# A change to a kernel

A Trainium2 kernel in raw Bass. Each change is traced through the code before it is run; then its result is given, and at the end why.

## The inputs

From the reference program:

~~~python
kernel_name = 'mk_perceiver_d1_seqx_r4_7b4057'
~~~

The reference program's inputs, by name, type and shape:

~~~text
x: float32 [32, 64, 512]
ctx_2048: float32 [32, 256, 512]
L0_xattn_wq: float32 [512, 512]
L0_xattn_bq: float32 [512]
L0_xattn_wkv: float32 [1024, 512]
L0_xattn_bkv: float32 [1024]
L0_xattn_wp: float32 [512, 512]
L0_xattn_bp: float32 [512]
L0_attn_norm_w: float32 [512]
L0_attn_in_proj_w: float32 [2048, 512]
L0_attn_conv_w: float32 [1024, 1, 4]
L0_attn_conv_b: float32 [1024]
L0_attn_x_proj_w: float32 [33, 1024]
L0_attn_dt_w: float32 [1024, 1]
L0_attn_dt_b: float32 [1024]
L0_attn_A_log: float32 [1024, 16]
L0_attn_D_param: float32 [1024]
L0_attn_out_proj_w: float32 [512, 1024]
L0_ffn_w1: float32 [2048, 512]
L0_ffn_g1: float32 [512]
L0_ffn_w2: float32 [2048, 512]
L0_ffn_g2: float32 [512]
L0_ffn_w3: float32 [512, 2048]
L0_ffn_g3: float32 [2048]
~~~

## The kernel

This version passes the check below. Parts that the changes do not touch are left out, as marked.

~~~python
from contextlib import ExitStack
import concourse.bass as bass
# ... lines 3 to 8 stand in the diff
P = 128
D = 512
B, L, LC = 32, 64, 256
NT = B * L
H, DH = 16, 32
DI = 1024
NS = 16
KC = 4
F = 2048
DC = D // P
U = NT // P
BU = P // L
CU = BU * LC
BLK = BU * DC
ROUND = 1.5 * 2.0 ** 23
class Chain:
    def __init__(self, eng, sem):
        self.eng, self.sem, self.base, self.n = eng, sem, 0, 0
    def link(self, ins):
        self.n += 1
        ins.then_inc(self.sem, 1)
        self.eng.wait_ge(self.sem, self.base + self.n)
    def enter(self, i, per):
        self.before, self.per = self.base + self.n, per
        self.base, self.n = self.before + i * per, 0
# ... lines 34 to 39 stand in the diff
    c["identb"] = ctx.enter_context(nc.sbuf_tensor("identb", [P, P], BF16))
    c["ones"] = ctx.enter_context(nc.sbuf_tensor("ones", [P, P], F32))
    c["mhalf"] = ctx.enter_context(nc.sbuf_tensor("mhalf", [P, 32], F32))
    c["rounder"] = ctx.enter_context(nc.sbuf_tensor("rounder", [P, 2], F32))
    zeroed = ctx.enter_context(nc.semaphore("zeroed"))
    made = ctx.enter_context(nc.semaphore("made"))
    with nc.Block() as block:
        @block.gpsimd
        def _(pool):
            pool.memset(c["ident"][:], 0.0).then_inc(zeroed, 1)
            pool.memset(c["ones"][:], 1.0)
            pool.memset(c["mhalf"][:], -0.5)
            pool.memset(c["rounder"][:, 0:1], ROUND)
            pool.memset(c["rounder"][:, 1:2], -ROUND)
# ... lines 54 to 57 left out
        def _(dve):
            dve.wait_ge(made, 1)
            dve.tensor_copy(c["identb"][:], c["ident"][:])
    return c
def xattn(nc, io, c, xres, statsout, w):
    with ExitStack() as ctx:
        def sb(name, shape, dt=F32):
# ... lines 65 to 71 stand in the diff
        wscale = sb("wscale", [P, 2, DC])
        winv = sb("winv", [P, 2, DC])
        cols = sb("cols", [P, 2 * DC])
# ... lines 75 to 83 stand in the diff
        mv = sb("mv", [P, U, 2])
        veps = sb("veps", [P, U])
        rstd = sb("rstd", [P, U])
        xn = sb("xn", [P, D])
        xint = sb("xint", [P, D], BF16)
        xmax, sx, isx = sb("xmax", [P, 1]), sb("sx", [P, 1]), sb("isx", [P, 1])
        sdiag = sb("sdiag", [P, P])
        sxB = sb("sxB", [P, P])
        xintT = sb("xintT", [P, DC, P], BF16)
        qT = sb("qT", [P, DC, P])
# ... lines 94 to 105 stand in the diff
        psO = ctx.enter_context(nc.psum_tensor("psO", [P, 2, 512], F32))
# ... lines 107 to 116 stand in the diff
        wsc_made = sem("wsc_made")
        xint_made, xint_turned, xintT_made = sem("xint_made"), sem("xint_turned"), sem("xintT_made")
        sdiag_made, sx_spread, sxB_made = sem("sdiag_made"), sem("sx_spread"), sem("sxB_made")
        q_done, qT_made, qblk_made = sem("q_done"), sem("qT_made"), sem("qblk_made")
        kv_done, kv_made = sem("kv_done"), sem("kv_made")
        s_done, max_made, exp_made = sem("s_done"), sem("max_made"), sem("exp_made")
        p_turned, probT_made, o_done = sem("p_turned"), sem("probT_made"), sem("o_done")
        on_made, oint_made, oint_turned = sem("on_made"), sem("oint_made"), sem("oint_turned")
        ointT_made, out_done, out_read = sem("ointT_made"), sem("out_done"), sem("out_read")
        SETUP_TURNS = 2 * DC + 1
        FIRST, LAST = 0, U - 1
        block = ctx.enter_context(nc.Block())
# ... lines 129 to 157 stand in the diff
            def spread_q(u, p, second):
                pool.wait_ge(qT_made, u + 1)
                if second:
                    pool.wait_ge(s_done, BLK * (u - 1))
                pool.sem_inc(pool_turns, 1)
                for j in range(4):
                    r = slice(DH * j, DH * j + DH)
                    ins = pool.tensor_copy(qblk[p][r, :, :, j, :], qT[r, :, :].rearrange("p c (b t) -> p c b t", b=BU))
                ins.then_inc(qblk_made, 1)
            spread_q(0, 0, False)
# ... lines 168 to 190 stand in the diff
            for k in range(DC):
                ins = dve.tensor_scalar(xn[:, k * P:(k + 1) * P], c["ident"][:], wscale[:, 1, k:k + 1], None, ALU.mult)
            ins.then_inc(wsc_made, 1)
            for u in range(U):
                if u % 4 == 0:
                    dve.wait_ge(x_in[u // 4], 16)
                link(dve.bn_stats(stats[:, u, :], xres[:, u, :]))
# ... lines 198 to 200 left out
            dve.wait_ge(w_turned, 2 * DC + 1)
            def quantise(row, scratch_max, s, inv, out):
                link(dve.tensor_reduce(scratch_max[:], row[:], AX.X, ALU.max, apply_absolute_value=True))
                link(dve.tensor_scalar(s[:], scratch_max[:], 1.0 / 127.0, 1e-8, ALU.mult, ALU.max))
                link(dve.reciprocal(inv[:], s[:]))
                link(dve.tensor_scalar(row[:], row[:], inv[:, 0:1], ROUND, ALU.mult, ALU.add))
                link(dve.tensor_scalar(row[:], row[:], ROUND + 127.0, ROUND - 127.0, ALU.min, ALU.max))
                return dve.tensor_scalar(out[:], row[:], ROUND, None, ALU.subtract)
            def prepare(u, first=False):
                link(dve.tensor_scalar(xn[:], xres[:, bass.ds(u, 1), :].rearrange("p a d -> p (a d)"),
                                       mv[:, bass.ds(u, 1), 0], rstd[:, bass.ds(u, 1)], ALU.subtract, ALU.mult))
                quantise(xn, xmax, sx, isx, xint).then_inc(xint_made, 1)
# ... lines 213 to 215 left out
            def queries(u, first=False):
                dve.wait_ge(q_done, u + 1)
                dve.wait_ge(sxB_made, u + 1)
                if not first:
                    dve.wait_ge(qblk_made, u)
                for k in range(DC):
                    ins = dve.scalar_tensor_tensor(qT[:, k, :], psQ[:, k, :], swq[:, k:k + 1], sxB[:],
                                                   ALU.mult, ALU.mult)
                link(ins)
                dve.tensor_tensor(qT[:], qT[:], bqs[:].unsqueeze(2).to_broadcast([P, DC, P]), ALU.add).then_inc(qT_made, 1)
            def maxima(u, i):
                dve.wait_ge(s_done, u * BLK + i + 1)
                if not (type(u) is int and u * BLK + i < 2):
# ... lines 229 to 243 stand in the diff
                dve.wait_ge(out_done, u + 1)
                dve.scalar_tensor_tensor(proj[:], psM[:], so[:, 0:1], swpB[:], ALU.mult, ALU.mult).then_inc(out_read, 1)
                dve.wait_ge(out_read, u + 1 + 1)
                link(dve.tensor_tensor(proj[:], proj[:], bpB[:], ALU.add))
                xu = xres[:, bass.ds(u, 1), :].rearrange("p a d -> p (a d)")
                link(dve.tensor_tensor(xu, xu, proj[:], ALU.add))
                dve.sem_inc(dve_turns, 1)
                dve.bn_stats(statsout[:, bass.ds(u, 1), :].rearrange("p a d -> p (a d)"), xu)
            def unit(u, before=True, after=True):
                for i in range(BLK):
                    if i < BLK - 1:
                        maxima(u, i + 1)
                    elif after:
# ... lines 257 to 264 stand in the diff
                        residual(u - 1)
            prepare(0, True)
            queries(0, True)
# ... lines 268 to 290 stand in the diff
                    act.wait_ge(o_done, (u - 1) * BLK)
                if k < DC:
                    ins = act.activation(kT[p][:, k, :], psK[:, k % 2, :], ACT.Identity, bias=cols[:, DC + k:DC + k + 1])
                else:
                    ins = act.copy(val[p][:, k - DC, :, 0:DH], psK[:, k % 2, :].rearrange("p (h e) -> p h e", e=DH))
                ins.then_inc(kv_made, 1)
            def xintT_out(u):
                act.wait_ge(xint_turned, u + 1)
                act.copy(xintT[:], psMb).then_inc(xintT_made, 1)
            def sx_out(u, first=False):
# ... lines 301 to 303 left out
                act.copy(sxB[:], psM[:, 0:P]).then_inc(sxB_made, 1)
            def ointT_out(u):
                act.wait_ge(oint_turned, u + 1)
                act.copy(ointT[:], psMb).then_inc(ointT_made, 1)
            def exps(u, i):
                n = u * BLK + i
                act.wait_ge(max_made, n + 1)
                if not (type(n) is int and n < 2):
# ... lines 312 to 316 left out
            def probT_out(u, i):
                n = u * BLK + i
                act.wait_ge(p_turned, n + 1)
                if not (type(n) is int and n < 2):
                    act.wait_ge(o_done, n - 1)
                act.copy(probT[:, i % 2].rearrange("p k t -> p (k t)"), psT[:]).then_inc(probT_made, 1)
            def unit(u, p, before=True, after=True):
                for i in range(BLK):
                    if i < BLK - 1:
# ... lines 326 to 328 left out
                    if after:
                        kv_out(u + 1, i, 1 - p, first=type(u) is int and u == 0)
                    probT_out(u, i)
                    if i == 1 and after:
                        xintT_out(u + 1)
                    if i == 2 and before:
# ... lines 335 to 344 stand in the diff
                for p in range(2):
                    unit(2 * i + 1 + p, 1 - p)
            unit(U - 1, 1, after=False)
# ... lines 348 to 367 stand in the diff
                    pe.wait_ge(qT_made, u)
                    if not (type(u) is int and u < 3):
                        pe.wait_ge(out_read, u - 2 + 1)
                for m in range(DC):
                    ins = pe.transpose(psMb[:, m, :], xint[:, m * P:(m + 1) * P], c["identb"][:])
                ins.then_inc(xint_turned, 1)
            def spread_sx(u, after_oint):
# ... lines 375 to 378 left out
                pe.matmul(psM[:, 0:P], c["ones"][:], sdiag[:], start=True, stop=True).then_inc(sx_spread, 1)
            def project_q(u):
                pe.wait_ge(sxB_made, u + 1)
                for k in range(DC):
                    for m in range(DC):
                        ins = pe.matmul(psQ[:, k, :], wT[0][:, m, k * P:(k + 1) * P], xintT[:, m, :],
                                        start=(m == 0), stop=(m == DC - 1))
# ... lines 386 to 400 stand in the diff
                b, k = i // DC, i % DC
                if i == 0:
                    pe.wait_ge(qblk_made, u + 1)
                    pe.wait_ge(kv_made, u * BLK + DC)
                if not (type(n) is int and n < 2):
                    pe.wait_ge(exp_made, n - 1)
                for j in range(2):
                    ins = pe.matmul(psS[:, i % 2, j * LC:(j + 1) * LC],
                                    qblk[p][:, k, b, 2 * j:2 * j + 2, :].rearrange("p h t -> p (h t)"),
                                    kT[p][:, k, b * LC:(b + 1) * LC], start=True, stop=True)
                ins.then_inc(s_done, 1)
            def turn_p(u, i):
                n = u * BLK + i
                pe.wait_ge(exp_made, n + 1)
                if not (type(n) is int and n < 1):
# ... lines 416 to 419 left out
                                           prob[:, i % 2, j, m * P:(m + 1) * P], c["ident"][:])
                ins.then_inc(p_turned, 1)
            def values(u, i, p, first=False):
                n = u * BLK + i
                b, k = i // DC, i % DC
# ... lines 425 to 439 stand in the diff
                for m in range(DC):
                    ins = pe.transpose(psMb[:, m, :], oint[:, m * P:(m + 1) * P], c["identb"][:])
                ins.then_inc(oint_turned, 1)
            def project_o(u):
                pe.wait_ge(ointT_made, u + 1)
                for m in range(DC):
                    ins = pe.matmul(psM[:], ointT[:, m, :], wT[1][:, m, :], start=(m == 0), stop=(m == DC - 1))
                ins.then_inc(out_done, 1)
            def unit(u, p, before=True, after=True):
                zero = type(u) is int and u == 0
                for i in range(BLK):
                    if i < BLK - 1:
# ... lines 452 to 454 left out
                    if after:
                        project_kv(u + 1, i, 1 - p)
# ... lines 457 to 459 left out
                    elif before:
                        values(u - 1, BLK - 1, 1 - p)
                    if i == 1 and after:
                        turn_x(u + 1)
                    if i == 2 and before:
# ... lines 465 to 469 left out
                    if i == 3 and after:
                        spread_sx(u + 1, before)
                    if i == 4 and after:
                        project_q(u + 1)
                    if i == 6 and before:
# ... lines 475 to 487 stand in the diff
                for p in range(2):
                    unit(2 * i + 1 + p, 1 - p)
            unit(U - 1, 1, after=False)
            values(U - 1, BLK - 1, 1)
            pe.wait_ge(out_read, U - 1 + 1)
# ... lines 493 to 495 left out
BG = TG // L
NG = NT // TG
EC = DI // P
NQ = 4
SLOTS = EC * NS // NQ
# ... lines 501 to 506 left out
EARLY = 4
HALF = [slice(0, EARLY), slice(EARLY, EC)]
TILES = [t[1:] for t in sorted([(t, "x", k) for k, t in enumerate(XSLOT)] + [(t, "z", k) for k, t in enumerate(ZSLOT)])]
PLACE = {tile: n % 4 for n, tile in enumerate(TILES)}
BEFORE = {tile: (TILES[n - 4], n < 4) for n, tile in enumerate(TILES)}
def mamba_tensors(nc, ctx):
# ... lines 513 to 525 stand in the diff
def mamba(nc, io, c, xres, statsin, statsout, w):
    with ExitStack() as ctx:
        def sb(name, shape, dt=F32):
            return ctx.enter_context(nc.sbuf_tensor(name, shape, dt))
        def sem(name):
            return ctx.enter_context(nc.semaphore(name))
        vec = w["vec"]
        normw = vec[:, 0:DC]
        tap = vec[:, DC:DC + EC * KC].rearrange("p (c k) -> p c k", k=KC)
        conv_b, dt_w, dt_b, skip = (vec[:, DC + EC * (KC + n):DC + EC * (KC + n + 1)] for n in range(4))
        decay = sb("decay", [P, EC, NS])
# ... lines 537 to 539 left out
        yr = sb("yr", [P, 2, D])
        xnT = sb("xnT", [P, DC, TG])
        xpad = sb("xpad", [P, 2, BG, L + KC - 1])
        cv = sb("cv", [P, 4, TG])
        thx, thz = sb("thx", [P, 2, TG]), sb("thz", [P, 2, TG])
        uT = [sb(f"uT{p}", [P, EC, TG]) for p in range(2)]
        zs = sb("zs", [P, EC, TG])
        dtT, duT = sb("dtT", [P, EC, TG]), sb("duT", [P, EC, TG])
        xss = sb("xss", [2 * NS + 1, TG])
        dtrow = sb("dtrow", [P, TG])
        bc = sb("bc", [P, 2, NS, TG])
        dA = sb("dA", [P, 2, NQ, BG, L])
        hs = sb("hs", [P, 4, NQ, TG])
        ssm = nc.dram_tensor("ssm_rows", (2 * NS + 1, TG), F32, kind="Internal").ap()
# ... lines 554 to 557 left out
        psO = ctx.enter_context(nc.psum_tensor("psO2", [P, 512], F32))
        dchain, achain, dve_turns = sem("dve_chain2"), sem("act_chain2"), sem("dve_turns2")
        sums_made, powers_made, zeros_made, aexp_made, ready = (sem(n) for n in (
            "sums_made", "powers_made", "zeros_made", "aexp_made", "ready"))
        yr_made, y_turned, xnT_made = sem("yr_made"), sem("y_turned"), sem("xnT_made")
        xt_done, zt_done, xp_done, ns_done, out_done = (sem(n) for n in (
            "xt_done", "zt_done", "xp_done", "ns_done", "out2_done"))
        xpad_made, xth_made, zth_made, xss_made, soft_made, dA_made = (sem(n) for n in (
            "xpad_made", "xth_made", "zth_made", "xss_made", "soft_made", "dA_made"))
        conv_made, u_made, zs_made, zraw_made, dt_made, scan_made, hc_made, gate_made, out_read = (sem(n) for n in (
            "conv_made", "u_made", "zs_made", "zraw_made", "dt_made", "scan_made", "hc_made", "gate_made", "out2_read"))
        du_made, dbu_made = sem("du_made"), sem("dbu_made")
        ssm_out, dtrow_in, turns = sem("ssm_out"), sem("dtrow_in"), sem("turns")
        bc_in = [sem(f"bc_in{q}") for q in range(4)]
        block = ctx.enter_context(nc.Block())
        @block.sync
        def _(sp):
            def wait(s, value):
                sp.wait_ge(s, value)
                sp.sem_inc(turns, 1)
            def rows(g, first=False):
# ... lines 579 to 582 left out
                sp.dma_start(ssm, xss[:]).then_inc(ssm_out, 16)
# ... lines 584 to 586 left out
                sp.dma_start(dtrow[:], ssm[2 * NS].partition_broadcast(P)).then_inc(dtrow_in, 16)
                for q in range(4):
# ... lines 589 to 592 left out
                    for n in range(2):
                        r = n * NS + q * NQ
                        sp.dma_start(bc[:, n, q * NQ:(q + 1) * NQ, :], ssm[r:r + NQ, :].partition_broadcast(P)).then_inc(bc_in[q], 16)
            rows(0, True)
            with sp.Fori(1, NG) as g:
                rows(g)
        @block.gpsimd
        def _(pool):
# ... lines 601 to 606 left out
            def drive(g, s, p):
# ... lines 608 to 612 left out
                if not (type(g) is int and g == 0 and s < 4):
                    pool.wait_ge(ns_done, SLOTS * g + s - 3)
                pool.tensor_tensor(hs[:, s % 4], duT[:, s // 4, :].unsqueeze(1).to_broadcast([P, NQ, TG]),
                                   bc[:, 0, q * NQ:(q + 1) * NQ, :], ALU.mult).then_inc(dbu_made, 1)
            def inputs(g, half, p):
                r = HALF[half]
                pool.wait_ge(dt_made, 2 * g + half + 1)
                pool.wait_ge(u_made, EC * (g + 1))
# ... lines 621 to 635 left out
        def _(dve):
            ch = Chain(dve, dchain)
            link = ch.link
# ... lines 639 to 643 left out
            dve.sem_inc(sums_made, 1)
            for k in range(DC):
                dve.tensor_scalar(w["win"][:, k, :], w["win"][:, k, :], normw[:, k:k + 1], None, ALU.mult)
            dve.tensor_scalar(vec[:, DC:DC + EC * (KC + 1)], vec[:, DC:DC + EC * (KC + 1)], 0.5, None, ALU.mult)
# ... lines 648 to 654 left out
            dve.sem_inc(sums_made, 1)
# ... lines 656 to 660 left out
            def norm(g, first=False):
                if not first:
                    dve.wait_ge(y_turned, 2 * g)
                for a in range(2):
                    x = xres[:, bass.ds(2 * g + a, 1), :].rearrange("p a d -> p (a d)")
                    v = bass.ds(2 * g + a, 1)
                    dve.tensor_scalar(yr[:, a, :], x, mv[:, v, 0], rr[:, v], ALU.subtract, ALU.mult).then_inc(yr_made, 1)
                    dve.tensor_scalar(x, x, gain[:, v], shift[:, v], ALU.mult, ALU.subtract)
            def convolve(g, k):
                dve.wait_ge(xpad_made, EC * g + k + 1)
                acc = cv[:, k % 4, :].rearrange("p (b t) -> p b t", b=BG)
                for t in range(KC - 1):
                    ins = dve.scalar_tensor_tensor(acc, xpad[:, k % 2, :, t:t + L], tap[:, k, t:t + 1], acc, ALU.mult, ALU.add)
# ... lines 674 to 676 left out
            def finish_u(g, k, p, first=False):
                dve.wait_ge(xth_made, EC * g + k + 1)
# ... lines 679 to 681 left out
            def finish_z(g, k):
                dve.wait_ge(zth_made, EC * g + k + 1)
                if not (type(g) is int and g == 0):
                    dve.wait_ge(gate_made, EC * (g - 1) + k + 1)
                dve.scalar_tensor_tensor(zs[:, k, :], thz[:, k % 2, :], 1.0, psP[:, PLACE["z", k], 0:TG], ALU.add, ALU.mult).then_inc(zs_made, 1)
            def dt_raw(g, half):
                dve.wait_ge(dtrow_in, 16 * g + 16)
                for k in range(EC)[HALF[half]]:
# ... lines 690 to 711 left out
            def residual(g, a):
                dve.wait_ge(out_done, 2 * g + a + 1)
                v = bass.ds(2 * g + a, 1)
                x = xres[:, v, :].rearrange("p a d -> p (a d)")
                dve.tensor_tensor(x, x, psO[:], ALU.add).then_inc(out_read, 1)
                dve.wait_ge(out_read, 2 * g + a + 1)
                dve.sem_inc(dve_turns, 1)
                dve.bn_stats(statsout[:, v, :].rearrange("p a d -> p (a d)"), x)
            def prepare(g, s, p):
                first = type(g) is int and g < 2
                if s == 0:
                    norm(g, type(g) is int and g == 0)
# ... lines 724 to 733 left out
            def group(g, p, before=True, after=True):
                for s in range(SLOTS):
# ... lines 736 to 740 left out
                    if s == 1 and before:
                        gate(g - 1, EC - 1, 1 - p)
# ... lines 743 to 745 left out
                    if before and s in (6, 9):
# ... lines 747 to 752 left out
            group(0, 0, before=False)
            with dve.Fori(0, NG // 2 - 1) as i:
                ch.enter(i, 2 * 24)
                for p in (1, 0):
                    group(2 * i + 2 - p, p)
            ch.leave(NG // 2 - 1)
            group(NG - 1, 1, after=False)
            gate(NG - 1, EC - 1, 1)
# ... lines 761 to 763 left out
        def _(act):
            ch = Chain(act, achain)
# ... lines 766 to 769 left out
            def decays(g, s, p):
                if s in (0, 4 * EARLY):
                    act.wait_ge(dt_made, 2 * g + 1 + s // (4 * EARLY))
                if not (type(g) is int and g == 0 and s < 2):
                    act.wait_ge(scan_made, SLOTS * g + s - 1)
                k = s // 4
                d = dtT[:, k, :].rearrange("p (b t) -> p b t", b=BG)[:, :, 1:L]
                for n in range(NQ):
                    m = s % 4 * NQ + n
                    ins = act.activation(dA[:, s % 2, n, :, 1:L], d, ACT.Exp, scale=decay[:, k, m:m + 1])
                ins.then_inc(dA_made, 1)
            def soften(g, half, part):
                r = HALF[half]
                if part == 0:
                    act.wait_ge(zraw_made, 2 * g + half + 1)
                    if not (type(g) is int and g == 0):
                        act.wait_ge(dbu_made, SLOTS * g - (1 - half) * 4 * (EC - EARLY))
                    ch.link(act.activation(duT[:, r, :], dtT[:, r, :], ACT.Abs))
                if part == 1:
                    ch.link(act.activation(duT[:, r, :], duT[:, r, :], ACT.Exp, scale=-1.0))
                if part == 2:
                    act.activation(duT[:, r, :], duT[:, r, :], ACT.Ln, bias=1.0).then_inc(soft_made, 1)
            def prepare(g, s, p):
                zero = type(g) is int and g == 0
                t = s - LAG
                if t in TSLOT:
                    a = TSLOT.index(t)
                    act.wait_ge(y_turned, 2 * g + a + 1)
                    act.copy(xnT[:, :, a * P:(a + 1) * P], psT[:].rearrange("p (c t) -> p c t", c=DC)).then_inc(xnT_made, 1)
                if t in XSLOT:
                    k = XSLOT.index(t)
                    act.wait_ge(xt_done, EC * g + k + 1)
                    if k > 1 or not zero:
                        act.wait_ge(conv_made, EC * g + k - 1)
                    if k > 3 or not zero:
                        act.wait_ge(u_made, EC * g + k - 3)
                    src = psP[:, PLACE["x", k], 0:TG]
                    act.copy(xpad[:, k % 2, :, KC - 1:], src.rearrange("p (b t) -> p b t", b=BG))
                    act.activation(cv[:, k % 4, :], src, ACT.Identity, bias=conv_b[:, k:k + 1],
                                   scale=tap[:, k, KC - 1:KC]).then_inc(xpad_made, 1)
                if t - 2 in XSLOT:
                    k = XSLOT.index(t - 2)
                    act.wait_ge(conv_made, EC * g + k + 1)
                    if k > 1 or not zero:
                        act.wait_ge(u_made, EC * g + k - 1)
                    act.activation(thx[:, k % 2, :], cv[:, k % 4, :], ACT.Tanh).then_inc(xth_made, 1)
                if t in ZSLOT:
                    k = ZSLOT.index(t)
                    act.wait_ge(zt_done, EC * g + k + 1)
                    if k > 1 or not zero:
                        act.wait_ge(zs_made, EC * g + k - 1)
                    act.activation(thz[:, k % 2, :], psP[:, PLACE["z", k], 0:TG], ACT.Tanh, scale=0.5).then_inc(zth_made, 1)
                if t == SSLOT:
# ... lines 823 to 825 left out
                    act.copy(xss[:], psX[0:2 * NS + 1, 0:TG]).then_inc(xss_made, 1)
# ... lines 827 to 849 left out
        def _(pe):
            def add_states(g, s):
                pe.wait_ge(hc_made, SLOTS * g + s + 1)
                k = s // 4
                if s % 4 == 0 and not (type(g) is int and g == 0 and k < 2):
                    pe.wait_ge(gate_made, EC * g + k - 1)
# ... lines 856 to 859 left out
            def project_out(g, a, part, p):
                if part == 0:
                    pe.wait_ge(gate_made, EC * (g + 1))
# ... lines 863 to 869 left out
            def prepare(g, s, p):
# ... lines 871 to 881 left out
                for kind, slots, done in (("x", XSLOT, xt_done), ("z", ZSLOT, zt_done)):
                    if s in slots:
# ... lines 884 to 887 left out
                        if not (zero and back):
                            pe.wait_ge(xpad_made if was == "x" else zs_made, EC * (g - back) + m + 1)
# ... lines 890 to 894 left out
                if s == SSLOT:
                    pe.wait_ge(u_made, EC * (g + 1))
# ... lines 897 to 925 left out
def ffn_weights(nc, io, c, wb, coef):
    with ExitStack() as ctx:
        def sb(name, shape, dt=F32):
            return ctx.enter_context(nc.sbuf_tensor(name, shape, dt))
        def sem(name):
            return ctx.enter_context(nc.semaphore(name))
# ... lines 932 to 934 left out
        w_in = [sem(f"w{j}_in") for j in range(3)]
        summed, spread, mean_made, tanh_made, ln_made, chain, wb_made = (sem(n) for n in (
# ... lines 937 to 939 left out
        with nc.Block() as block:
            @block.sync
            def _(sp):
                for j, n in enumerate((DC, DC, HK)):
                    sp.dma_start(raw[j][:].rearrange("p (c k) -> p c k", c=n),
                                 io[f"w{j + 1}"].rearrange("(c p) k -> p c k", p=P)).then_inc(w_in[j], 16)
            @block.vector
            def _(dve):
                link = Chain(dve, chain).link
                for j in range(3):
                    dve.wait_ge(w_in[j], 16)
                    dve.tensor_reduce(sums[:, j:j + 1], raw[j][:], AX.X, ALU.add, apply_absolute_value=True).then_inc(summed, 1)
                    dve.wait_ge(spread, j + 1)
                    dve.tensor_scalar(mean[:, j:j + 1], psW[:, j:j + 1], 1.0 / (F * D), None, ALU.mult).then_inc(mean_made, 1)
                    dve.wait_ge(mean_made, 2 * j + 1)
                    link(dve.tensor_scalar(inv[:, j:j + 1], mean[:, j:j + 1], EPS_W, None, ALU.add))
                    dve.reciprocal(inv[:, j:j + 1], inv[:, j:j + 1]).then_inc(mean_made, 1)
# ... lines 957 to 968 left out
            def _(pe):
                for j in range(3):
# ... lines 971 to 973 left out
                    pe.matmul(psW[:, j:j + 1], c["ones"][:], sums[:, j:j + 1], start=True, stop=True).then_inc(spread, 1)
# ... lines 975 to 981 left out
def ffn(nc, io, c, xres, statsin, wb, coef):
    with ExitStack() as ctx:
        def sb(name, shape, dt=F32):
            return ctx.enter_context(nc.sbuf_tensor(name, shape, dt))
        def sem(name):
            return ctx.enter_context(nc.semaphore(name))
# ... lines 988 to 1010 left out
        g_in, chain = sem("g_in"), sem("dve_chain3")
        sums_made, powers_made = sem("sums3_made"), sem("powers3_made")
        yr_made, ga1_made, ga2_made, isa_made, aint_made, aclip_made, a_turned, aT_made = (sem(n) for n in (
            "yr3_made", "ga1_made", "ga2_made", "isa_made", "aint_made", "aclip_made", "a_turned", "aT_made"))
        g_done, u_done, th_made, h_made, sq_made, hg_made, hmax_made = (sem(n) for n in (
            "g_done", "u3_done", "th3_made", "h_made", "sq_made", "hg_made", "hmax_made"))
        sq_summed, rh_made, ish_made, hint_made, hclip_made, h_turned, hT_made = (sem(n) for n in (
            "sq_summed", "rh_made", "ish_made", "hint_made", "hclip_made", "h_turned", "hT_made"))
        d_done, row_made, stored, kk_made = sem("d_done"), sem("row_made"), sem("stored"), sem("kk_made")
        block = ctx.enter_context(nc.Block())
        @block.sync
        def _(sp):
            for t, name in ((gB[0], "g1"), (gB[1], "g2"), (g3B, "g3")):
                sp.dma_start(t[:], io[name].partition_broadcast(P)).then_inc(g_in, 16)
            out = io["out"].rearrange("(u p) d -> u p d", p=P)
            with sp.Fori(0, U) as u:
                sp.wait_ge(row_made, u + 1)
                sp.dma_start(out[bass.ds(u, 1)].rearrange("a p d -> (a p) d"), row[:]).then_inc(stored, 16)
            sp.wait_ge(stored, 16 * U)
# ... lines 1030 to 1060 left out
        def _(dve):
            ch = Chain(dve, chain)
# ... lines 1063 to 1074 left out
            def prepare(u, first=False):
# ... lines 1076 to 1078 left out
                dve.tensor_scalar(yr[:], xres[:, v, :].rearrange("p a d -> p (a d)"), mv[:, v, 0], rr[:, v],
                                  ALU.subtract, ALU.mult).then_inc(yr_made, 1)
# ... lines 1081 to 1085 left out
            def scale_inputs(u, first=False):
# ... lines 1087 to 1089 left out
                dve.reciprocal(isa[:], sa[:]).then_inc(isa_made, 1)
            def clip_inputs(u):
                for j in range(2):
                    dve.wait_ge(aint_made, 2 * u + j + 1)
                    dve.tensor_scalar(qa[:, j, :], qa[:, j, :], ROUND + 127.0, ROUND - 128.0, ALU.min, ALU.max).then_inc(aclip_made, 1)
# ... lines 1095 to 1110 left out
            def hidden_max(u, s):
                dve.wait_ge(hg_made, HC * u + s + 1)
                dve.tensor_reduce(hmax[:, s:s + 1], hg[:, 512 * s:512 * s + 512], AX.X, ALU.max,
                                  apply_absolute_value=True).then_inc(hmax_made, 1)
# ... lines 1115 to 1126 left out
            def clip_hidden(u):
                dve.wait_ge(hint_made, u + 1)
                dve.tensor_scalar(qh[:], qh[:], ROUND + 127.0, ROUND - 128.0, ALU.min, ALU.max).then_inc(hclip_made, 1)
# ... lines 1130 to 1330 left out
def program(nc, io, phases=3):
# ... lines 1332 to 1344 left out
def kernel(**inputs):
# ... lines 1346 to 1370 left out
    arrays, io = {}, {}
    for name, v in laid.items():
        arrays["in_" + name] = np.ascontiguousarray(v)
        io[name] = nc.dram_tensor("in_" + name, v.shape, mybir.dt.from_np(v.dtype), kind="ExternalInput").ap()
    io["out"] = nc.dram_tensor("out_x", (NT, D), F32, kind="ExternalOutput").ap()
# ... lines 1376 to 1378 left out
~~~

## The check

Each version is built for the chip and then run in the instruction-level simulator with its race detector on. The run must end, and the outputs must be finite and agree with the reference within bounds. A version can fail by a data race, a semaphore race, a deadlock, NaN or inf, wrong values, a read of memory that it has not written, or a refusal by the build. The simulator fills memory that was never written with NaN and refuses most reads of bytes that still belong to an earlier tile. The race detector takes semaphore waits and drains, with what follows from them, as order. Queue order serves between TensorE's matmuls and transposes, except in the row-tile case below; on another engine it does not order a compute instruction's write after an earlier compute instruction's read, whatever the distance. It also counts as data races, when nothing orders them, two engines on one PSUM bank and 32-partition quadrant, reads included; two matmuls from different row tiles of one tiling mode into one bank and quadrant; and two Pool instructions in which different Q7 cores both read or both write the same 16 partitions, the cores being counted from each operand's start partition. A wait on an engine's compute instruction covers its earlier compute instructions. Most reads of SBUF or PSUM bytes last written under another tensor's name are refused, padding included.

## Change 1, to the kernel above

~~~diff
--- before.py
+++ after.py
@@ -3,6 +3,7 @@
 from concourse import mybir
 F32 = mybir.dt.float32
 BF16 = mybir.dt.bfloat16
+F32R = mybir.dt.float32r
 ALU = mybir.AluOpType
 ACT = mybir.ActivationFunctionType
 AX = mybir.AxisListType
@@ -34,6 +35,8 @@
     def leave(self, turns):
         assert self.n == self.per, (self.n, self.per)
         self.base, self.n = self.before + turns * self.per, 0
+def next_place(nc):
+    return -(-nc.sbuf_base // 32) * 32
 def constants(nc, ctx):
     c = {}
     c["ident"] = ctx.enter_context(nc.sbuf_tensor("ident", [P, P], F32))
@@ -65,7 +68,11 @@
             return ctx.enter_context(nc.sbuf_tensor(name, shape, dt))
         def sem(name):
             return ctx.enter_context(nc.semaphore(name))
-        wkvT = sb("wkvT", [P, DC, 2 * D])
+        def at(name, shape, offset):
+            return nc.alloc_sbuf_tensor_at(name, shape, F32, offset=offset)[:]
+        WKV_BYTES = DC * 2 * D * 4
+        wkv_hi = at("wkv_hi", [P, DC, 2 * D], w["win_at"])
+        wkv_lo, wkv_raw = (at(n, [P, DC, 2 * D], w["win_at"] + WKV_BYTES) for n in ("wkv_lo", "wkv_raw"))
         wint = [sb("wq_int", [P, DC, D], BF16), sb("wp_int", [P, DC, D], BF16)]
         wT = [sb("wqT", [P, DC, D], BF16), sb("wpT", [P, DC, D], BF16)]
         wmax = sb("wmax", [P, 2, DC])
@@ -75,9 +82,13 @@
         bqs = sb("bqs", [P, DC])
         swq = sb("swq", [P, DC])
         bvB, bpB, swpB = sb("bvB", [P, D]), sb("bpB", [P, D]), sb("swpB", [P, D])
-        ctxT = [sb(f"ctxT{p}", [P, DC, CU]) for p in range(2)]
+        ctx_hi = [sb(f"ctx_hi{p}", [P, DC, CU])[:] for p in range(2)]
+        ctx_at = next_place(nc)
+        sb("ctx_area", [P, 2, DC, CU])
+        ctx_lo, ctx_raw = ([at(f"{n}{p}", [P, DC, CU], ctx_at + p * DC * CU * 4) for p in range(2)]
+                           for n in ("ctx_lo", "ctx_raw"))
         kT = [sb(f"kT{p}", [P, DC, CU]) for p in range(2)]
-        wnat = kT
+        wnat = [w["wout"][:, DC * n:DC * n + DC, :] for n in range(2)]
         val = [sb(f"val{p}", [P, CU // P, H, DH + 1]) for p in range(2)]
         qblk = [sb(f"qblk{p}", [P, DC, BU, 4, L]) for p in range(2)]
         stats = sb("stats", [P, U, 6])
@@ -94,12 +105,12 @@
         nmax = sb("nmax", [P, 2, 2])
         prob = sb("prob", [P, 2, 2, LC])
         probT = sb("probT", [P, 2, 4, P])
-        rden = sb("rden", [P, H])
+        rden = sb("rden", [P, 2, 2, DC])
         on = sb("on", [P, D])
         omax, so, iso = sb("omax", [P, 1]), sb("so", [P, 1]), sb("iso", [P, 1])
         oint = sb("oint", [P, D], BF16)
         ointT = sb("ointT", [P, DC, P], BF16)
-        proj = on
+        proj = xn
         psK = ctx.enter_context(nc.psum_tensor("psK", [P, 2, 512], F32))
         psS = ctx.enter_context(nc.psum_tensor("psS", [P, 2, 512], F32))
         psT = ctx.enter_context(nc.psum_tensor("psT", [P, 512], F32))
@@ -107,10 +118,12 @@
         psM = ctx.enter_context(nc.psum_tensor("psM", [P, 512], F32))
         psMb = psM[:, 0:256].bitcast(BF16).rearrange("p (c t) -> p c t", c=DC)
         psQ = psM[:, :].rearrange("p (c t) -> p c t", c=DC)
-        o_heads = psO[:, :, 0:8 * (DH + 1)].rearrange("p k (h e) -> p k h e", e=DH + 1)
+        pair_w = 2 * (DH + 1)
+        o_pairs = psO[:, :, 0:DC * pair_w].rearrange("p k (q e) -> p k q e", e=pair_w)
         x_in = [sem(f"x_in{i}") for i in range(4)]
         wnat_in, vec_in, wkv_in = sem("wnat_in"), sem("vec_in"), sem("wkv_in")
         ctx_in = [sem("ctx_in0"), sem("ctx_in1")]
+        ctx_hi_made, ctx_split, wkv_hi_made, wkv_split = (sem(n) for n in ("ctx_hi_made", "ctx_split", "wkv_hi_made", "wkv_split"))
         dchain, pool_turns, dve_turns = sem("dve_chain"), sem("pool_turns"), sem("dve_turns")
         veps_made, rstd_made, prefilled = sem("veps_made"), sem("rstd_made"), sem("prefilled")
         wint_made, w_turned, wT_made = sem("wint_made"), sem("w_turned"), sem("wT_made")
@@ -129,29 +142,43 @@
         @block.sync
         def _(sp):
             xs = io["x"].rearrange("(u p) d -> p u d", p=P)
+            wkv = io["wkvT"].rearrange("(c p) k -> p c k", p=P)
+            def load_first(p):
+                sp.dma_start(ctx_raw[p], io["ctxT"][p]).then_inc(ctx_in[p], 16)
+            load_first(0)
+            sp.dma_start(wkv_raw[:, :, 0:D], wkv[:, :, 0:D]).then_inc(wkv_in, 16)
+            sp.dma_start(cols[:], io["qk_bias"]).then_inc(vec_in, 16)
+            for n, name in enumerate(("wq", "wp")):
+                sp.dma_start(wnat[n], io[name].rearrange("(c p) k -> p c k", p=P)).then_inc(wnat_in, 16)
+            sp.dma_start(wkv_raw[:, :, D:2 * D], wkv[:, :, D:2 * D]).then_inc(wkv_in, 16)
             for i in range(4):
                 sp.dma_start(xres[:, 4 * i:4 * i + 4, :], xs[:, 4 * i:4 * i + 4, :]).then_inc(x_in[i], 16)
-                if i == 0:
-                    for n, name in enumerate(("wq", "wp")):
-                        sp.dma_start(wnat[n][:], io[name].rearrange("(c p) k -> p c k", p=P)).then_inc(wnat_in, 16)
-                    sp.dma_start(cols[:], io["qk_bias"]).then_inc(vec_in, 16)
-                    sp.dma_start(bvB[:], io["bv"].partition_broadcast(P)).then_inc(vec_in, 16)
-                    sp.dma_start(bpB[:], io["bp"].partition_broadcast(P)).then_inc(vec_in, 16)
-                    sp.dma_start(wkvT[:], io["wkvT"].rearrange("(c p) k -> p c k", p=P)).then_inc(wkv_in, 16)
-                    for p in range(2):
-                        sp.dma_start(ctxT[p][:], io["ctxT"][p]).then_inc(ctx_in[p], 16)
+            sp.dma_start(bvB[:], io["bv"].partition_broadcast(P)).then_inc(vec_in, 16)
+            sp.dma_start(bpB[:], io["bp"].partition_broadcast(P)).then_inc(vec_in, 16)
+            load_first(1)
+            sp.wait_ge(wint_made, 2)
             load_mamba(sp, io, w)
             def load(u, p):
                 sp.wait_ge(kv_done, (u - 1) * BLK)
-                sp.dma_start(ctxT[p][:], io["ctxT"][bass.ds(u, 1)].rearrange("a p c t -> (a p) c t")).then_inc(ctx_in[p], 16)
+                sp.dma_start(ctx_raw[p], io["ctxT"][bass.ds(u, 1)].rearrange("a p c t -> (a p) c t")).then_inc(ctx_in[p], 16)
             with sp.Fori(1, U // 2) as i:
                 for p in range(2):
                     load(2 * i + p, p)
+            sp.wait_ge(kv_done, U * BLK)
+            load_win(sp, io, w)
         @block.gpsimd
         def _(pool):
+            def split_ctx(u, p):
+                pool.wait_ge(ctx_in[p], (u - p) * 8 + 16)
+                pool.sem_inc(pool_turns, 1)
+                pool.tensor_copy(ctx_hi[p].bitcast(F32R), ctx_raw[p]).then_inc(ctx_hi_made, 1)
+                pool.wait_ge(ctx_hi_made, u + 1)
+                pool.tensor_tensor(ctx_lo[p].bitcast(F32R), ctx_raw[p], ctx_hi[p], ALU.subtract).then_inc(ctx_split, 1)
+            split_ctx(0, 0)
             for p in range(2):
                 pool.memset(qblk[p][:], 0.0).then_inc(prefilled, 1)
                 pool.memset(val[p][:, :, :, DH:DH + 1], 1.0).then_inc(prefilled, 1)
+            split_ctx(1, 1)
             pool.wait_ge(veps_made, 1)
             pool.tensor_tensor(rstd[:], veps[:], c["mhalf"][:, 0:U], ALU.pow).then_inc(rstd_made, 1)
             pool.wait_ge(prefilled, 4)
@@ -168,23 +195,32 @@
             spread_q(1, 1, False)
             with pool.Fori(1, U // 2) as i:
                 for p in range(2):
+                    split_ctx(2 * i + p, p)
                     spread_q(2 * i + p, p, True)
         @block.vector
         def _(dve):
             ch = Chain(dve, dchain)
             link = ch.link
             dve.sem_inc(out_read, 1)
+            def split_wkv(n):
+                dve.wait_ge(wkv_hi_made, n + 1)
+                part = slice(n * D, n * D + D)
+                dve.tensor_tensor(wkv_lo[:, :, part].bitcast(F32R), wkv_raw[:, :, part], wkv_hi[:, :, part],
+                                  ALU.subtract).then_inc(wkv_split, 1)
+            split_wkv(0)
             dve.wait_ge(wnat_in, 32)
             for n in range(2):
-                link(dve.tensor_reduce(wmax[:, n, :], wnat[n][:], AX.X, ALU.max, apply_absolute_value=True))
+                link(dve.tensor_reduce(wmax[:, n, :], wnat[n], AX.X, ALU.max, apply_absolute_value=True))
             link(dve.tensor_scalar(wscale[:], wmax[:], 1.0 / 127.0, 1e-8, ALU.mult, ALU.max))
             link(dve.reciprocal(winv[:], wscale[:]))
             for n in range(2):
                 for k in range(DC):
                     w = wnat[n][:, k, :]
                     link(dve.tensor_scalar(w, w, winv[:, n, k:k + 1], ROUND, ALU.mult, ALU.add))
-                link(dve.tensor_scalar(wnat[n][:], wnat[n][:], ROUND + 127.0, ROUND - 127.0, ALU.min, ALU.max))
-                dve.tensor_scalar(wint[n][:], wnat[n][:], ROUND, None, ALU.subtract).then_inc(wint_made, 1)
+                link(dve.tensor_scalar(wnat[n], wnat[n], ROUND + 127.0, ROUND - 127.0, ALU.min, ALU.max))
+                dve.tensor_scalar(wint[n][:], wnat[n], ROUND, None, ALU.subtract).then_inc(wint_made, 1)
+                if n == 0:
+                    split_wkv(1)
             dve.wait_ge(vec_in, 48)
             dve.tensor_scalar(swq[:], wscale[:, 0, :], DH ** -0.5, None, ALU.mult).then_inc(wsc_made, 1)
             dve.tensor_scalar(bqs[:], cols[:, 0:DC], DH ** -0.5, None, ALU.mult).then_inc(wsc_made, 1)
@@ -229,15 +265,21 @@
                     dve.wait_ge(exp_made, u * BLK + i - 1)
                 dve.tensor_reduce(nmax[:, i % 2, :], psS[:, i % 2, :].rearrange("p (h k) -> p h k", h=2), AX.X,
                                   ALU.max, negate=True).then_inc(max_made, 1)
-            def normalise(u, first=False):
-                dve.wait_ge(o_done, (u + 1) * BLK)
-                link(dve.reciprocal(rden[:].rearrange("p (k h) -> p k h", k=2), o_heads[:, :, :, DH]))
-                for k in range(2):
-                    ins = dve.tensor_tensor(on[:, 256 * k:256 * k + 256].rearrange("p (h e) -> p h e", e=DH),
-                                            o_heads[:, k, :, 0:DH],
-                                            rden[:, 8 * k:8 * k + 8].unsqueeze(2).to_broadcast([P, 8, DH]), ALU.mult)
+            def evacuate(u, b):
+                dve.wait_ge(o_done, u * BLK + (b + 1) * DC)
+                for hp in range(2):
+                    r, e = slice(L * hp, L * hp + L), hp * (DH + 1)
+                    ins = dve.reciprocal(rden[r, b], o_pairs[r, :, :, e + DH])
+                link(ins)
+                on_v = on[b * L:(b + 1) * L, :].rearrange("t (k q g e) -> t k q g e", k=2, q=DC, g=2)
+                for hp in range(2):
+                    r, e = slice(L * hp, L * hp + L), hp * (DH + 1)
+                    for k in range(2):
+                        ins = dve.tensor_tensor(on_v[:, k, :, hp, :], o_pairs[r, k, :, e:e + DH],
+                                                rden[r, b, k, :].unsqueeze(2).to_broadcast([L, DC, DH]), ALU.mult)
                 ins.then_inc(on_made, 1)
-                dve.wait_ge(on_made, u + 1)
+            def normalise(u):
+                dve.wait_ge(on_made, 2 * u + 2)
                 link(dve.tensor_tensor(on[:], on[:], bvB[:], ALU.add))
                 quantise(on, omax, so, iso, oint).then_inc(oint_made, 1)
             def residual(u):
@@ -257,8 +299,12 @@
                         maxima(u + 1, 0)
                     if i == 0 and after:
                         prepare(u + 1)
+                    if i == 0 and before:
+                        evacuate(u - 1, 1)
                     if i == 1 and before:
                         normalise(u - 1)
+                    if i == 4:
+                        evacuate(u, 0)
                     if i == 5 and after:
                         queries(u + 1)
                     if i == 7 and before:
@@ -268,23 +314,23 @@
             maxima(0, 0)
             unit(0, before=False)
             with dve.Fori(0, U // 2 - 1) as i:
-                ch.enter(i, 2 * 16)
+                ch.enter(i, 2 * 17)
                 for p in range(2):
                     unit(2 * i + 1 + p)
             ch.leave(U // 2 - 1)
             unit(U - 1, after=False)
+            evacuate(U - 1, 1)
             normalise(U - 1)
             residual(U - 1)
         @block.scalar
         def _(act):
-            for n in range(2):
-                for k in range(DC):
-                    act.wait_ge(w_turned, n * DC + k + 1)
-                    act.copy(wT[n][:, :, k * P:(k + 1) * P], psMb).then_inc(wT_made, 1)
-            act.wait_ge(w_turned, 2 * DC + 1)
-            act.copy(swpB[:], psM[:]).then_inc(wT_made, 1)
-            act.wait_ge(vec_in, 48)
-            act.wait_ge(prefilled, 4)
+            def wkv_high(n):
+                act.wait_ge(wkv_in, 16 * (n + 1))
+                part = slice(n * D, n * D + D)
+                act.copy(wkv_hi[:, :, part].bitcast(F32R), wkv_raw[:, :, part]).then_inc(wkv_hi_made, 1)
+            def weights_out(n, k):
+                act.wait_ge(w_turned, n * DC + k + 1)
+                act.copy(wT[n][:, :, k * P:(k + 1) * P], psMb).then_inc(wT_made, 1)
             def kv_out(u, k, p, first=False):
                 act.wait_ge(kv_done, u * BLK + k + 1)
                 if not first and k == 0:
@@ -335,10 +381,21 @@
                         ointT_out(u - 1)
                     if i == 3 and after:
                         sx_out(u + 1)
+            wkv_high(0)
+            act.wait_ge(vec_in, 16)
+            act.wait_ge(prefilled, 4)
+            for k in range(DC):
+                kv_out(0, k, 0, True)
+                if k == 0:
+                    wkv_high(1)
+            for k in range(DC):
+                for n in range(2 * k, 2 * k + 2):
+                    weights_out(n // DC, n % DC)
+                kv_out(0, DC + k, 0, True)
+            act.wait_ge(w_turned, 2 * DC + 1)
+            act.copy(swpB[:], psM[:]).then_inc(wT_made, 1)
             xintT_out(0)
             sx_out(0, True)
-            for k in range(BLK):
-                kv_out(0, k, 0, True)
             exps(0, 0)
             unit(0, 0, before=False)
             with act.Fori(0, U // 2 - 1) as i:
@@ -348,20 +405,19 @@
             ointT_out(U - 1)
         @block.tensor
         def _(pe):
-            for n in range(2):
-                pe.wait_ge(wint_made, n + 1)
-                for k in range(DC):
-                    if n * DC + k:
-                        pe.wait_ge(wT_made, n * DC + k)
-                    for m in range(DC):
-                        ins = pe.transpose(psMb[:, m, :], wint[n][:, k, m * P:(m + 1) * P], c["identb"][:])
-                    ins.then_inc(w_turned, 1)
-            pe.wait_ge(wT_made, 2 * DC)
-            pe.wait_ge(wsc_made, 3)
-            ins = pe.matmul(psM[:], c["ones"][:], xn[:], start=True, stop=True)
-            ins.then_inc(w_turned, 1)
-            pe.wait_ge(wT_made, SETUP_TURNS)
-            pe.wait_ge(prefilled, 4)
+            def turn_weights(n, k):
+                if k == 0:
+                    pe.wait_ge(wint_made, n + 1)
+                if n * DC + k:
+                    pe.wait_ge(wT_made, n * DC + k)
+                for m in range(DC):
+                    ins = pe.transpose(psMb[:, m, :], wint[n][:, k, m * P:(m + 1) * P], c["identb"][:])
+                ins.then_inc(w_turned, 1)
+            def spread_swp():
+                pe.wait_ge(wT_made, 2 * DC)
+                pe.wait_ge(wsc_made, 3)
+                pe.matmul(psM[:], c["ones"][:], xn[:], start=True, stop=True).then_inc(w_turned, 1)
+                pe.wait_ge(wT_made, SETUP_TURNS)
             def turn_x(u, first=False):
                 pe.wait_ge(xint_made, u + 1)
                 if not first:
@@ -386,15 +442,20 @@
                 ins.then_inc(q_done, 1)
             def project_kv(u, k, p, first=False):
                 if k == 0:
-                    pe.wait_ge(ctx_in[p], (u - p) * 8 + 16)
+                    pe.wait_ge(ctx_split, u + 1)
+                if first and k % DC == 0:
+                    pe.wait_ge(wkv_split, k // DC + 1)
                 if not (first and k < 2):
                     pe.wait_ge(kv_made, u * BLK + k - 1)
-                for m in range(DC):
-                    if k < DC:
-                        w, t = wkvT[:, m, k * P:(k + 1) * P], ctxT[p][:, m, :]
-                    else:
-                        w, t = ctxT[p][:, m, (k - DC) * P:(k - DC + 1) * P], wkvT[:, m, D:2 * D]
-                    ins = pe.matmul(psK[:, k % 2, :], w, t, start=(m == 0), stop=(m == DC - 1))
+                parts = ((wkv_hi, ctx_hi[p]), (wkv_lo, ctx_hi[p]), (wkv_hi, ctx_lo[p]))
+                for n, (w, t) in enumerate(parts):
+                    for m in range(DC):
+                        if k < DC:
+                            still, moving = w[:, m, k * P:(k + 1) * P], t[:, m, :]
+                        else:
+                            still, moving = t[:, m, (k - DC) * P:(k - DC + 1) * P], w[:, m, D:2 * D]
+                        ins = pe.matmul(psK[:, k % 2, :], still.bitcast(F32R), moving.bitcast(F32R),
+                                        start=(n + m == 0), stop=(n == 2 and m == DC - 1))
                 ins.then_inc(kv_done, 1)
             def scores(u, i, p):
                 n = u * BLK + i
@@ -425,15 +486,14 @@
                 pe.wait_ge(probT_made, n + 1)
                 if i == 0:
                     pe.wait_ge(kv_made, (u + 1) * BLK)
-                    if not first:
-                        pe.wait_ge(on_made, u)
+                if k == 0 and not (first and i == 0):
+                    pe.wait_ge(on_made, 2 * u + b)
                 for j in range(2):
-                    for hp in range(2):
-                        h = 4 * k + 2 * j + hp
-                        for m in range(2):
-                            ins = pe.matmul(o_heads[b * L:(b + 1) * L, h // 8, h % 8, :],
-                                            probT[:, i % 2, 2 * j + m, hp * L:(hp + 1) * L],
-                                            val[p][:, 2 * b + m, h, :], start=(m == 0), stop=(m == 1))
+                    q = 2 * k + j
+                    for m in range(2):
+                        ins = pe.matmul(o_pairs[:, q // DC, q % DC, :], probT[:, i % 2, 2 * j + m, :],
+                                        val[p][:, 2 * b + m, 2 * q:2 * q + 2, :].rearrange("p h e -> p (h e)"),
+                                        start=(m == 0), stop=(m == 1))
                 ins.then_inc(o_done, 1)
             def turn_o(u):
                 pe.wait_ge(oint_made, u + 1)
@@ -475,13 +535,16 @@
                         if after:
                             pe.wait_ge(qT_made, u + 2)
                         project_o(u - 1)
-            pe.wait_ge(vec_in, 48)
+            for k in range(DC):
+                project_kv(0, k, 0, True)
+            for k in range(DC):
+                for n in range(2 * k, 2 * k + 2):
+                    turn_weights(n // DC, n % DC)
+                project_kv(0, DC + k, 0, True)
+            spread_swp()
             turn_x(0, True)
             spread_sx(0, False)
             project_q(0)
-            pe.wait_ge(wkv_in, 16)
-            for k in range(BLK):
-                project_kv(0, k, 0, True)
             scores(0, 0, 0)
             unit(0, 0, before=False)
             with pe.Fori(0, U // 2 - 1) as i:
@@ -513,13 +576,15 @@
     def sb(name, shape, dt=F32):
         return ctx.enter_context(nc.sbuf_tensor(name, shape, dt))
     w = {
-        "win": sb("winT", [P, DC, 2 * DI]), "wout": sb("woutT", [P, EC, D]), "xproj": sb("xprojT", [P, EC, 2 * NS + 1]),
+        "win_at": next_place(nc), "win": sb("winT", [P, DC, 2 * DI]), "wout": sb("woutT", [P, EC, D]), "xproj": sb("xprojT", [P, EC, 2 * NS + 1]),
         "alog": sb("alog", [P, EC, NS]), "vec": sb("vec", [P, DC + EC * (KC + 4)]),
     }
     w["in"] = ctx.enter_context(nc.semaphore("mamba_weights_in"))
     return w
+def load_win(sp, io, w):
+    sp.dma_start(w["win"][:], io["win"].rearrange("(c p) k -> p c k", p=P)).then_inc(w["in"], 16)
 def load_mamba(sp, io, w):
-    for name in ("win", "wout", "xproj"):
+    for name in ("wout", "xproj"):
         sp.dma_start(w[name][:], io[name].rearrange("(c p) k -> p c k", p=P)).then_inc(w["in"], 16)
     sp.dma_start(w["alog"][:], io["alog"].rearrange("(c p) k -> p c k", p=P)).then_inc(w["in"], 16)
     sp.dma_start(w["vec"][:], io["vec"]).then_inc(w["in"], 16)
~~~

### Trace

1. Hunks in order.
 - Adds `F32R` and `next_place`.
 - `wkvT` becomes `wkv_hi`, `wkv_lo`, `wkv_raw`, placed inside winT.
 - `ctxT` becomes `ctx_hi`, plus `ctx_lo`/`ctx_raw` over `ctx_area`; `wnat` moves from `kT` into `wout`.
 - `rden` is reshaped, `proj` becomes `xn`, `o_heads` becomes `o_pairs`, and four semaphores are added.
 - Sync loads are reordered: `wkv_in` now gets two DMAs, and win is loaded last.
 - Pool gains `split_ctx`; Vector gains `split_wkv` and `evacuate`, with `normalise` cut and the chain at 17.
 - Scalar gains `wkv_high`, and kv setup is interleaved with weight turns.
 - PE: `project_kv` runs three float32r products, `values` is paired, setup is reordered.
 - `mamba_tensors` gains `win_at`; `load_win` is split off.

2. Placement. winT is 4*2048*4 = 32768 bytes per partition. `wkv_hi` is 4*1024*4 = 16384 bytes at the start; `wkv_lo` and `wkv_raw` both lie at +16384, so they fit exactly and share bytes. Does any reader use a stale name? `split_wkv(n)` reads raw columns of half n and writes lo over the same elements, after `dve.wait_ge(wkv_hi_made, n + 1)`. Half 1 is disjoint from half 0, and PE reads lo only after `pe.wait_ge(wkv_split, k // DC + 1)`. The names hold. SBUF: -16 KiB for `wkvT`, +16 KiB for `ctx_area`; `rden` stays 16 floats.

3. ctx buffers. `split_ctx(u, p)` waits `ctx_in[p]` at 16 for u = 0, 1, 32 for u = 2, 3, and 128 for u = 15, one DMA per step. `load(u, p)` waits `kv_done` at `(u - 1) * BLK`: 8 for u = 2, so unit 0's matmuls have read `ctx_hi[0]` and `ctx_lo[0]`. The Pool subtract waits `ctx_hi_made` at u+1. For the bytes of these buffers, closed by those waits.

4. `wnat` in `wout`. The later wout DMA follows `sp.wait_ge(wint_made, 2)`; that increment sits on the last reader of `wnat`. `load_win` follows `kv_done` 128, after every reader of `wkv_hi` and `wkv_lo`. The five loads on `w["in"]` remain five; the waiting lines are left out.

5. `wkv_in`. Sync issues `wkv_raw[:, :, 0:D]` with `.then_inc(wkv_in, 16)`, then cols, two wnat loads, and `wkv_raw[:, :, D:2 * D]` with `.then_inc(wkv_in, 16)`. There is no wait between them. Scalar runs `act.wait_ge(wkv_in, 16 * (n + 1))`: 16 for n = 0, 32 for n = 1. Does 16 mean that half 0 landed? The Trainium skill's page on DMA says that a DMA's 16 comes as increments from up to 16 engines finishing independently, and that with two in-flight DMAs on one semaphore a wait on the first count can pass from the second's early increments. It also says completion is not FIFO per issuing engine. So 15 from the first and 1 from the second reach 16 while part of half 0 is missing. Nothing holds the second DMA until `wkv_high(0)` has passed. The wait can be met by different increments. The suspicion stands.

6. `vec_in`. cols, bvB and bpB each add 16. The old waits were all for 48, the total. Scalar now has `act.wait_ge(vec_in, 16)` before reading `cols[:, DC + k]` as a bias, while the bvB and bpB DMAs may be in flight: Sync issues them later, again with no wait between. The same defect appears on a second semaphore. Vector's `dve.wait_ge(vec_in, 48)` is for the total and is sound; `wnat_in` 32 is also the total.

7. `values` and `evacuate`. Pair q = 2k+j gives banks q//4 of `psO`, 4*66 = 264 columns each, under 512. Output is 128 partitions (two heads by 64 tokens). Each start/stop pair completes before the next in its bank. b = 0 waits `on_made` 2u and b = 1 waits 2u+1; `evacuate` adds one per b. For u = 0: i = 0 has no wait, i = 4 waits 1, which comes from `evacuate(0, 0)` after `o_done` 4. For u = 1, i = 0 it waits 2. Vector reaches `evacuate(u - 1, 1)` at i = 0, needing `o_done` 8u, from `values(u - 1, BLK - 1, 1 - p)` at PE's i = 0. No cycle. The head order "k q g e" equals h = 2q+g.

8. Is `on` overwritten while the last quantise read is open? `evacuate(u, 0)` waits on `o_done` u*8+4. The position of `turn_o(u - 1)`, which waits for `oint_made`, falls in left-out lines, so this order cannot be read in full.

9. `proj = xn`. The last read of xn in `prepare(u + 1)` carries `xint_made`; `queries(u + 1)` at i = 5 waits `q_done`, which follows `turn_x`'s `xint_made` wait and the copy. `residual(u - 1)` at i = 7 writes after that. Its final read of `proj` is linked before the next `prepare`. Ordered.

10. Chain count: prepare 6, evacuate 2, normalise 6, queries 1, residual 2, total 17, equal to `ch.enter(i, 2 * 17)`. Setup interleave: PE does four kv steps, then two turns and one kv step, four times; Scalar drains in the same order, with `wkv_high(1)` after the first. `split_wkv(1)` needs that and comes after `wnat[0]`'s rounding. No deadlock shows.

11. Weighing. Aliases, accumulation and counts close. The setup waits on 16 of a shared semaphore do not: `wkv_in` first, then `vec_in`. Both sit at the start of the kernel and exist on every schedule as waits that increments from different DMAs can meet. Missing bytes would be a consequence. The forecast is a semaphore race at `act.wait_ge(wkv_in, 16 * (n + 1))` with n = 0 or at `act.wait_ge(vec_in, 16)`.

Verdict before the run: it fails with a semaphore race (chance of passing: 10 in 100).

### Result

The version failed with a semaphore race.

~~~text
SemaphoreRace: Activation (I-875) waits for semaphore $109 wkv_in >= 16, which can be met by SP (I-89) (incremented it to 16) and also by SP (I-93) (incremented it to 32): on hardware the wait may pass after either.
~~~

## Why change 1 failed

Another version passed the same check. Against the failing version (the hunks that bear on the fault; 2 others are left out):

~~~diff
--- before.py
+++ after.py
@@ -121,7 +121,7 @@
         pair_w = 2 * (DH + 1)
         o_pairs = psO[:, :, 0:DC * pair_w].rearrange("p k (q e) -> p k q e", e=pair_w)
         x_in = [sem(f"x_in{i}") for i in range(4)]
-        wnat_in, vec_in, wkv_in = sem("wnat_in"), sem("vec_in"), sem("wkv_in")
+        wnat_in, cols_in, vec_in, wk_in, wv_in = (sem(n) for n in ("wnat_in", "cols_in", "vec_in", "wk_in", "wv_in"))
         ctx_in = [sem("ctx_in0"), sem("ctx_in1")]
         ctx_hi_made, ctx_split, wkv_hi_made, wkv_split = (sem(n) for n in ("ctx_hi_made", "ctx_split", "wkv_hi_made", "wkv_split"))
         dchain, pool_turns, dve_turns = sem("dve_chain"), sem("pool_turns"), sem("dve_turns")
@@ -146,11 +146,11 @@
             def load_first(p):
                 sp.dma_start(ctx_raw[p], io["ctxT"][p]).then_inc(ctx_in[p], 16)
             load_first(0)
-            sp.dma_start(wkv_raw[:, :, 0:D], wkv[:, :, 0:D]).then_inc(wkv_in, 16)
-            sp.dma_start(cols[:], io["qk_bias"]).then_inc(vec_in, 16)
+            sp.dma_start(wkv_raw[:, :, 0:D], wkv[:, :, 0:D]).then_inc(wk_in, 16)
+            sp.dma_start(cols[:], io["qk_bias"]).then_inc(cols_in, 16)
             for n, name in enumerate(("wq", "wp")):
                 sp.dma_start(wnat[n], io[name].rearrange("(c p) k -> p c k", p=P)).then_inc(wnat_in, 16)
-            sp.dma_start(wkv_raw[:, :, D:2 * D], wkv[:, :, D:2 * D]).then_inc(wkv_in, 16)
+            sp.dma_start(wkv_raw[:, :, D:2 * D], wkv[:, :, D:2 * D]).then_inc(wv_in, 16)
             for i in range(4):
                 sp.dma_start(xres[:, 4 * i:4 * i + 4, :], xs[:, 4 * i:4 * i + 4, :]).then_inc(x_in[i], 16)
             sp.dma_start(bvB[:], io["bv"].partition_broadcast(P)).then_inc(vec_in, 16)
@@ -221,7 +224,8 @@
                 dve.tensor_scalar(wint[n][:], wnat[n], ROUND, None, ALU.subtract).then_inc(wint_made, 1)
                 if n == 0:
                     split_wkv(1)
-            dve.wait_ge(vec_in, 48)
+            dve.wait_ge(cols_in, 16)
+            dve.wait_ge(vec_in, 32)
             dve.tensor_scalar(swq[:], wscale[:, 0, :], DH ** -0.5, None, ALU.mult).then_inc(wsc_made, 1)
             dve.tensor_scalar(bqs[:], cols[:, 0:DC], DH ** -0.5, None, ALU.mult).then_inc(wsc_made, 1)
             for k in range(DC):
@@ -325,7 +329,7 @@
         @block.scalar
         def _(act):
             def wkv_high(n):
-                act.wait_ge(wkv_in, 16 * (n + 1))
+                act.wait_ge((wk_in, wv_in)[n], 16)
                 part = slice(n * D, n * D + D)
                 act.copy(wkv_hi[:, :, part].bitcast(F32R), wkv_raw[:, :, part]).then_inc(wkv_hi_made, 1)
             def weights_out(n, k):
@@ -382,7 +386,7 @@
                     if i == 3 and after:
                         sx_out(u + 1)
             wkv_high(0)
-            act.wait_ge(vec_in, 16)
+            act.wait_ge(cols_in, 16)
             act.wait_ge(prefilled, 4)
             for k in range(DC):
                 kv_out(0, k, 0, True)
~~~

Sync issues `wkv_raw[:, :, 0:D]` and later `wkv_raw[:, :, D:2 * D]`, each with `.then_inc(wkv_in, 16)`, and waits for nothing between them. Scalar's `act.wait_ge(wkv_in, 16 * (n + 1))` asks for 16 at n = 0, a partial count. The message says that 16 can be met by I-89 (to 16) or I-93 (to 32). These are the two half loads, the only DMAs that add to `wkv_in`: cols, wq and wp are the three DMAs issued between them.

The Trainium skill's DMA page states the rule: each DMA's 16 is made of separate engine increments, and two DMAs in flight on one semaphore can fill the count together. For example, 15 from the first plus 1 from the second passes with half 0 incomplete.

The repair gives each half its own semaphore, `wk_in` and `wv_in`, and waits with `act.wait_ge((wk_in, wv_in)[n], 16)`. Each wait is then for one DMA's full count, so this is a cure.

The earlier kernel was protected because a single DMA loaded `wkvT` and its wait was for that DMA's 16. A chip could be harmed too: the same page reports stale data from exactly this sharing, so `wkv_hi` could be copied from bytes not yet landed (not run here).

The trace in hindsight. The forecast was right, decided by step 5, which reached the reported wait and both increments. Step 8 is wrong in saying that the order cannot be read: `evacuate` calls `link(ins)` on its reciprocals before it writes `on`, and that wait covers Vector's earlier quantise read. Step 6's second fault, `act.wait_ge(vec_in, 16)` while three DMAs add 48, is real by the same rule but not in the message; the passing version removes it with `cols_in` at 16 and `vec_in` at 32. Step 7's place for PE's last `values` call rests on left-out lines; step 10's 6 for `prepare` also spans some, though 17 agrees with `ch.enter(i, 2 * 17)`. The result does not settle the deadlock check.

To carry over. When a change splits one load into several DMAs, or moves a wait from a semaphore's total to a partial count, check whether another DMA on that semaphore can be in flight before the DMAs that the wait counts have completed.
